# A change to a kernel

A Trainium2 kernel in Tile. Each change is traced through the code before it is run; then its result is given, and at the end why.

## The inputs

From the reference program:

~~~python
kernel_name = 'mk_conv_attn_hybrid_d4_conv_nchw256_e68af1'
~~~

The reference program's inputs, by name, type and shape:

~~~text
x: float32 [4, 256, 32, 32]
L0_conv_norm_g: float32 [256]
L0_conv_norm_b: float32 [256]
L0_conv_in_w: float32 [772, 256]
L0_conv_conv_w: float32 [512, 4]
L0_conv_conv_b: float32 [512]
L0_conv_dt_bias: float32 [4]
L0_conv_A_log: float32 [4]
L0_conv_Dp: float32 [4]
L0_conv_rms_w: float32 [256]
L0_conv_out_w: float32 [256, 256]
L0_conv_se1_w: float32 [64, 256]
L0_conv_se1_b: float32 [64]
L0_conv_se2_w: float32 [256, 64]
L0_conv_se2_b: float32 [256]
L1_conv_g_w: float32 [1, 256]
L1_conv_g_b: float32 [1]
L1_conv_theta_w: float32 [1, 256]
L1_conv_theta_b: float32 [1]
L1_conv_phi_w: float32 [1, 256]
L1_conv_phi_b: float32 [1]
L1_conv_w_w: float32 [256, 1]
L1_conv_w_b: float32 [256]
L1_conv_bn_gamma: float32 [256]
L1_conv_bn_beta: float32 [256]
L2_attn_Wq: float32 [256, 256]
L2_attn_bq: float32 [256]
L2_attn_Wk: float32 [256, 256]
L2_attn_bk: float32 [256]
L2_attn_Wv: float32 [256, 256]
L2_attn_bv: float32 [256]
L2_ffn_Wg: float32 [256, 8]
L2_ffn_bg: float32 [8]
L2_ffn_W1: float32 [8, 256, 1024]
L2_ffn_b1: float32 [8, 1024]
L2_ffn_W2: float32 [8, 1024, 256]
L2_ffn_b2: float32 [8, 256]
L3_attn_W_qk: float32 [2, 256, 256]
L3_attn_b_qk: float32 [2, 256]
L3_attn_W_v: float32 [256, 256]
L3_attn_b_v: float32 [256]
L3_attn_gamma: float32 [256]
L3_attn_beta: float32 [256]
L3_ffn_U_i: float32 [256, 256]
L3_ffn_V_i: float32 [256, 256]
L3_ffn_b_i: float32 [256]
L3_ffn_U_f: float32 [256, 256]
L3_ffn_V_f: float32 [256, 256]
L3_ffn_b_f: float32 [256]
L3_ffn_U_c: float32 [256, 256]
L3_ffn_V_c: float32 [256, 256]
L3_ffn_b_c: float32 [256]
L3_ffn_U_o: float32 [256, 256]
L3_ffn_V_o: float32 [256, 256]
L3_ffn_b_o: float32 [256]
~~~

## The kernel

This version passes the check below. Parts that the changes do not touch are left out, as marked.

~~~python
from contextlib import ExitStack
from types import SimpleNamespace
import concourse.bass as bass
import concourse.tile as tile
from concourse import mybir
from concourse._compat import with_exitstack
from concourse.masks import make_identity, make_lower_triangular, make_upper_triangular
F32 = mybir.dt.float32
BF16 = mybir.dt.bfloat16
I32 = mybir.dt.int32
AF = mybir.ActivationFunctionType
ALU = mybir.AluOpType
AX = mybir.AxisListType
PSUM = bass.MemoryType.PSUM
DRAM = bass.MemoryType.DRAM
P = 128
B = 4
L = 1024
T = B * L
D = 256
C = D // P
W = 512
NBLK = T // W
BPI = L // W
NT = T // P
TPI = L // P
TPB = W // P
EPS = 1e-5
NH = 4
HD = 64
NXBC = 4
DCONV = 4
NSE = 64
E = 8
# ... lines 35 to 38 left out
NE = NT - TPI
EARLY = (2 * NE * P - E * (TW - 1)) // TW
TILES = (2 * T + E * (P - 1)) // TW - EARLY
# ... lines 42 to 71 left out
def _setup(s):
# ... lines 73 to 75 left out
    rows = s.const.tile([P, NROW], F32, name="rows")
# ... lines 77 to 83 left out
    s.ident = s.const.tile([P, P], F32, name="ident")
    make_identity(nc, s.ident)
    s.upper = s.const.tile([P, P], F32, name="upper")
    make_upper_triangular(nc, s.upper, diag=True)
    s.lower = s.const.tile([P, P], F32, name="lower")
    make_lower_triangular(nc, s.lower, diag=False)
    s.ones = s.const.tile([P, P], F32, name="ones")
    nc.vector.memset(s.ones, 1.0)
# ... lines 92 to 94 left out
    s.power = s.const.tile([P, TPI], F32, name="power")
    nc.vector.memset(s.power, -0.5)
    s.xn = s.dram.tile([T + P, D + 2], F32, name="xn")
    s.xn_early = s.dram.tile([NE * P, D + 2], F32, name="xn_early")
    s.acc = s.dram.tile([T + P, D], F32, name="acc")
    zero = s.const.tile([P, D + 2], F32, name="zero")
    nc.gpsimd.memset(zero, 0.0)
    for v in (s.xn, s.acc):
# ... lines 103 to 115 left out
def _normalise(s, pool, dst, src, mv):
    _scaled(s, dst, src, mv, _rstd(s, pool, mv))
def _rstd(s, pool, mv):
    n = mv.shape[1]
    rstd = pool.tile([P, n], F32, name=f"rstd{n}", bufs=3)
    s.nc.gpsimd.tensor_scalar_add(rstd, mv[:, :, 1], EPS)
    s.nc.gpsimd.tensor_tensor(rstd, rstd, s.power[:, :n], ALU.pow)
    return rstd
def _scaled(s, dst, src, mv, rstd):
    for j in range(dst.shape[1]):
        s.nc.vector.tensor_scalar(
            dst[:, j, :], src[:, j, :], mv[:, j, 0:1], rstd[:, j : j + 1],
            ALU.subtract, ALU.mult,
        )
def _turn(s, p, src, k):
    for j in range(src.shape[1]):
        s.nc.tensor.transpose(p[:, j, :], src[:, j, bass.ts(k, P)], s.ident)
def _layer0_and_1(s):
    nc, tc = s.nc, s.tc
    off = DCONV - 1
    with ExitStack() as ctx:
        keep = ctx.enter_context(tc.tile_pool(name="l0_keep", bufs=1))
        w = keep.tile([P, C, NW["w_l0"]], F32, name="w_l0")
        nc.scalar.dma_start(w, s.d["w_l0"].rearrange("(k p) n -> p k n", p=P))
        se2 = keep.tile([NSE, D], F32, name="se2")
        nc.scalar.dma_start(se2, s.d["w_se2"])
        wide = keep.tile([P, 2, D], F32, name="wide")
# ... lines 143 to 145 left out
        v = SimpleNamespace(
            w_zdt=w[:, :, :ZDT], w_xbc=w[:, :, ZDT : ZDT + 512], w_out=w[:, :, 772:1028],
            w_se1=w[:, :, 1028:1092], se2=se2, se2_b=wide[:, 0, :], beta=wide[:, 1, :],
            out_t=keep.tile([P, C, D], F32, name="out_t"),
            w_in=keep.tile([P, C, NSE], F32, name="w_in"),
            three=keep.tile([P, C, 3], F32, name="three"),
            of_x=keep.tile([P, NT, C, 3], F32, name="of_x"),
            of_y=keep.tile([P, NT, 3], F32, name="of_y"),
            xbc=[keep.tile([P, NXBC, off + L], F32, name=f"xbc{b}") for b in range(B)],
            zs=[keep.tile([P, TPI, D], F32, name=f"zs{b}") for b in range(B)],
            dtr=keep.tile([P, NT, NH], F32, name="dtr"),
            ss=keep.tile([P, NT], F32, name="ss"),
        )
        for x in v.xbc:
            nc.gpsimd.memset(x[:, :, :off], 0.0)
        with tc.tile_pool(name="conv", bufs=2, side="right") as conv, ExitStack() as body:
            _project(s, v, keep, conv)
            v.dt, v.decay, v.total, v.tail = v.decays
            s.w_l2 = _weights(s, "w_l2")
            tc.keep_in_program_order(s.w_load)
            pools = SimpleNamespace(
                scan=body.enter_context(tc.tile_pool(name="ssm", bufs=2)),
# ... lines 168 to 171 left out
            for b in range(B):
                for c in range(TPI):
                    _scan(s, v, pools, b, c)
                    _by_channel(s, v, pools, b, c)
                    if b == 0 and c % 2 == 0:
                        _convolve_last(s, v, pools, conv, c // 2)
                    if b == 0 and c == TPI - 1:
                        _out_weights(s, v, pools)
                    if b > 0 and c == 1:
                        held = _attention(s, v, pools, b - 1)
                    if b > 0 and c >= TPI // 2:
                        n = 1 if b == B - 1 else 2
                        for j in range(n * (c - TPI // 2), n * (c - TPI // 2 + 1)):
                            _out(s, v, pools, b - 1, j, held, "p_o")
            beside = [
                lambda j=j: _out(s, v, pools, B - 2, j, held, "ptr") for j in range(TPI // 2, TPI)
            ]
            last = _attention(s, v, pools, B - 1, beside)
            for j in range(TPI):
                _out(s, v, pools, B - 1, j, last, "ptr")
        _layer1(s, v)
def _project(s, v, keep, conv):
    nc, tc = s.nc, s.tc
    off = DCONV - 1
    with ExitStack() as ctx:
        one = ctx.enter_context(tc.tile_pool(name="proj_one", bufs=1))
        pool = ctx.enter_context(tc.tile_pool(name="proj", bufs=2))
        ps = ctx.enter_context(tc.tile_pool(name="proj_ps", bufs=3, space=PSUM))
        turner = one.tile([P, C, 3 + P], F32, name="turner")
        for k in range(C):
            nc.vector.tensor_copy(turner[:, k, 3:], s.ident)
# ... lines 203 to 207 left out
        def load(i):
            b, t0 = divmod(i * W, L)
# ... lines 210 to 212 left out
            for j in range(TPB):
# ... lines 214 to 219 left out
                nc.scalar.copy(s.rows[:, n, :].rearrange("p (k q) -> p k q", k=C), p[:, :, 3:])
                nc.vector.tensor_copy(v.of_x[:, n], p[:, :, :3])
            at = slice(i * TPB, (i + 1) * TPB)
# ... lines 223 to 227 left out
        def turn(i):
            u = pool.tile([P, C, W], F32, name="u")
            for k in range(C):
                p = ps.tile([P, W], F32, name="p_w", bufs=4)
                _turn(s, p.rearrange("p (j t) -> p j t", t=P), held[i], k)
                nc.scalar.activation(
                    u[:, k, :], p, AF.Identity,
                    bias=s.col["norm_b"][:, k : k + 1], scale=s.col["norm_g"][:, k : k + 1],
                )
            held[i] = u
        def project(i):
            u = held.pop(i)
            b, t0 = divmod(i * W, L)
            for j in range(TPB):
# ... lines 242 to 247 left out
                nc.scalar.activation(v.zs[b][:, n, :], p[:, :D], AF.Silu)
                nc.vector.tensor_add(v.dtr[:, b * TPI + n, :], p[:, D:], s.row["dt_bias"])
            for m in range(NXBC):
# ... lines 251 to 255 left out
                nc.scalar.copy(v.xbc[b][:, m, off + t0 : off + t0 + W], p)
        def convolve(b):
            for m in range(NXBC):
                acc = _convolution(
                    s, v, conv, b, m, slice(0, L), s.col["conv_w"], s.col["conv_b"]
                )
                nc.scalar.activation(v.xbc[b][:, m, off:], acc, AF.Silu)
        load(0)
        load(1)
        turn(0)
        for i in range(NBLK):
            if i + 2 < NBLK:
                load(i + 2)
            if i + 1 < NBLK:
                turn(i + 1)
# ... lines 271 to 284 stand in the diff
def _convolution(s, v, conv, b, m, at, w, bias):
    nc = s.nc
    x = v.xbc[b][:, m, :]
    acc = conv.tile([P, L], F32, name="acc")[:, : at.stop - at.start]
    tap = w[:, m * DCONV : (m + 1) * DCONV]
    def shifted(j):
        return x[:, at.start + j : at.stop + j]
    nc.scalar.activation(
        acc, shifted(DCONV - 1), AF.Identity, bias=bias[:, m : m + 1], scale=tap[:, DCONV - 1 :]
    )
    for j in range(DCONV - 1):
        nc.vector.scalar_tensor_tensor(
            acc, shifted(j), tap[:, j : j + 1], acc, ALU.mult, ALU.add
        )
    return acc
def _convolve_last(s, v, pools, conv, m):
    nc = s.nc
    if m == 0:
        v.half_w = pools.out.tile([P, NXBC * DCONV], F32, name="half_w", bufs=1)
        v.half_b = pools.out.tile([P, NXBC], F32, name="half_b", bufs=1)
        nc.gpsimd.tensor_scalar_mul(v.half_w, s.col["conv_w"], 0.5)
        nc.gpsimd.tensor_scalar_mul(v.half_b, s.col["conv_b"], 0.5)
    acc = _convolution(s, v, conv, B - 1, m, slice(W, L), v.half_w, v.half_b)
    dst = v.xbc[B - 1][:, m, _tokens(B - 1, W, L)]
    nc.scalar.activation(dst, acc, AF.Tanh)
    nc.vector.scalar_tensor_tensor(dst, dst, 1.0, acc, ALU.add, ALU.mult)
def _decays(s, keep, pool, ps, dtr):
    nc, tc = s.nc, s.tc
    shape = [P, NT, NH]
    dt = keep.tile(shape, F32, name="dt")
    a = keep.tile(shape, F32, name="a")
    head = keep.tile(shape, F32, name="head")
    total = keep.tile(shape, F32, name="total")
    tail = keep.tile(shape, F32, name="tail")
    e = pool.tile(shape, F32, name="e", bufs=1)
    nc.vector.scalar_tensor_tensor(e, dtr, -1.0, dtr, ALU.mult, ALU.max)
    nc.scalar.activation(e, e, AF.Exp, scale=-1.0)
# ... lines 322 to 329 left out
    nc.vector.scalar_tensor_tensor(den, e1, -1.0, none, ALU.add, ALU.add)
# ... lines 331 to 333 left out
    nc.vector.scalar_tensor_tensor(dt, dtr, 0.0, num, ALU.max, ALU.add)
    na = pool.tile([P, NH], F32, name="na")
    tc.keep_in_program_order(nc.scalar.activation(na, s.row["A_log"], AF.Exp))
    nc.vector.scalar_tensor_tensor(a, dt, -1.0, _bc(na, 1, NT), ALU.mult, ALU.mult)
    flat = a.rearrange("p n h -> p (n h)")
    for mat, dst in ((s.upper, head), (s.ones, total), (s.lower, tail)):
        p = ps.tile([P, ZDT], F32, name="p_z", bufs=2)[:, : NT * NH]
        nc.tensor.matmul(p, mat, flat, start=True, stop=True)
        nc.scalar.activation(dst.rearrange("p n h -> p (n h)"), p, AF.Exp)
    nc.vector.tensor_mul(tail, tail, dt)
    return dt, (a, head), total, tail
def _scan(s, v, pools, b, c):
    nc, pool, ps = s.nc, pools.scan, pools.ps
    (a, head), xbc, zs = v.decay, v.xbc[b], v.zs[b]
    if c == 0:
        v.state = pool.tile([P, NH, HD], F32, name="state")
    state = v.state
    n = b * TPI + c
    t = _tokens(b, c * P, (c + 1) * P)
    bT, cT = xbc[:, 2, t], xbc[:, 3, t]
    ptr = ps.tile([P, 4, P], F32, name="ptr")
    for m in range(3):
        nc.tensor.transpose(ptr[:, m, :], xbc[:, m, t], s.ident)
    nc.tensor.matmul(ptr[:, 3, :], bT, cT, start=True, stop=True)
    xb = pool.tile([P, 3, P], F32, name="xb")
    nc.scalar.copy(xb, ptr[:, :3, :])
    gm = pool.tile([P, P], F32, name="gm")
    nc.vector.tensor_mul(gm, ptr[:, 3, :], s.upper)
    xh = xb[:, :2, :].rearrange("p c (h d) -> p (c h) d", d=HD)
    au = pool.tile([P, NH, P], F32, name="au")
    for h in range(NH):
        nc.scalar.mul(au[:, h, :], s.upper, a[:, n, h : h + 1])
    pd = ps.tile([P, NH, P], F32, name="pd", bufs=1)
# ... lines 367 to 372 left out
    py = ps.tile([P, NH, HD], F32, name="py", bufs=1)
# ... lines 374 to 386 left out
    if c < TPI - 1:
# ... lines 388 to 393 left out
    nc.vector.tensor_mul(zs[:, c, :], zs[:, c, :], y.rearrange("p h d -> p (h d)"))
    sq = pool.tile([P, D], F32, name="sq")
    nc.scalar.activation(sq, zs[:, c, :], AF.Square, accum_out=v.ss[:, n : n + 1])
def _out_weights(s, v, pools):
    nc, pool, ps = s.nc, pools.out, pools.ps
# ... lines 399 to 404 left out
    for m in range(C):
        p = ps.tile([P, W], F32, name="p_o")
        for k in range(C):
            nc.tensor.transpose(p[:, bass.ts(k, P)], v.w_out[:, k, bass.ts(m, P)], s.ident)
        nc.scalar.copy(v.out_t[:, m, :], p[:, :D])
    p = ps.tile([P, W], F32, name="p_o")
    for m in range(C):
        for k in range(C):
            nc.tensor.matmul(
                p[:, bass.ts(m, NSE)], v.out_t[:, k, bass.ts(m, P)], v.w_se1[:, k, :],
                start=k == 0, stop=k == C - 1,
# ... lines 416 to 433 stand in the diff
    def fill(product):
        if beside:
            with s.tc.issue_after(product.ins):
# ... lines 437 to 452 stand in the diff
            p, v.w_in[:, k, :], pooled[:, k : k + 1], start=k == 0, stop=k == C - 1
        )
    fill(mm)
    hdn = pool.tile([NSE, P], F32, name="hdn")
    nc.scalar.activation(
        hdn, p.to_broadcast([NSE, P]), AF.Relu, bias=s.col["se1_b"][:NSE], scale=1.0 / L
    )
    p = small(P, D + C)
    nc.tensor.matmul(p[:, :D], hdn, v.se2, start=True, stop=True)
    for k in range(C):
        mm = nc.tensor.matmul(
            p[:, D + k : D + k + 1], v.se2[:, bass.ts(k, P)], hdn[:, :1], start=True, stop=True
        )
    fill(mm)
    fill(mm)
# ... lines 468 to 470 left out
    nc.scalar.activation(att, att, AF.Tanh, scale=0.5)
    nc.vector.tensor_scalar(att, att, 0.5, 0.5, ALU.mult, ALU.add)
    mine = pool.tile([P, C, 3], F32, name="mine")
    nc.vector.tensor_mul(mine, v.three, _bc(att[:, D:], 2, 3))
    p = small(P, C * 3)
    for m in range(C):
        for k in range(C):
            mm = nc.tensor.matmul(
                p[:, 3 * m : 3 * (m + 1)], v.out_t[:, k, bass.ts(m, P)], mine[:, k, :],
                start=k == 0, stop=k == C - 1,
            )
    fill(mm)
    w = pool.tile([P, C, D + 3], F32, name="w_att")
    nc.vector.tensor_mul(w[:, :, :D], v.w_out, _bc(att[:, :D], 1, C))
    nc.scalar.copy(w[:, :, D:], p.rearrange("p (m i) -> p m i", i=3))
    return w
# ... lines 487 to 503 stand in the diff
    s.m_qk = s.const.tile([P, C, D], F32, name="m_qk")
    s.b_qk = s.const.tile([P, C], F32, name="b_qk")
    def matrix(m):
        p = ps.tile([P, D], F32, name=f"p_q{m}")
        for k in range(C):
            nc.tensor.matmul(
                p, wq[:, k, bass.ts(m, P)], wk[:, k, :], start=k == 0, stop=k == C - 1
            )
        nc.scalar.copy(s.m_qk[:, m, :], p)
    def bias():
        p = ps.tile([P, C], F32, name="p_b")
        for m in range(C):
            for k in range(C):
                nc.tensor.matmul(
                    p[:, m : m + 1], wk[:, k, bass.ts(m, P)], s.col["bq"][:, k : k + 1],
# ... lines 519 to 525 stand in the diff
        pool = ctx.enter_context(tc.tile_pool(name="l1", bufs=1))
# ... lines 527 to 537 stand in the diff
        all3 = new("all3", NT, 3)
        nc.vector.tensor_add(all3, v.of_x[:, :, 0, :], v.of_x[:, :, 1, :])
        nc.vector.tensor_add(all3, all3, v.of_y)
        g = new("g", NT)
        nc.vector.tensor_scalar(g, all3[:, :, 2], s.row["g_b"], 1.0 / L, ALU.add, ALU.mult)
        prod = new("prod", NT)
        nc.vector.scalar_tensor_tensor(
            prod, all3[:, :, 1], s.row["phi_b"], g, ALU.add, ALU.mult
        )
        dot = new("dot", B)
        nc.vector.tensor_reduce(dot, prod.rearrange("p (b n) -> p b n", b=B), AX.X, ALU.add)
# ... lines 549 to 551 left out
        nc.vector.scalar_tensor_tensor(
            y.rearrange("p (b n) -> p b n", b=B),
            all3[:, :, 0].rearrange("p (b n) -> p b n", b=B), s.row["theta_b"],
            _bc(dots, 2, TPI), ALU.add, ALU.mult,
# ... lines 556 to 562 left out
        part = new("part", 1)
        nc.vector.tensor_reduce(part, y, AX.X, ALU.add)
        mean = total("sum", part)
# ... lines 566 to 568 left out
        nc.vector.scalar_tensor_tensor(square, y, 1.0, y, ALU.mult, ALU.mult, accum_out=part2)
        var = total("sum2", part2)
        scale = new("scale", C)
        nc.vector.tensor_scalar(scale, w2, var, EPS, ALU.mult, ALU.add)
        nc.gpsimd.tensor_tensor(scale, scale, s.power[:, :C], ALU.pow)
        nc.gpsimd.tensor_mul(scale, scale, wg)
        p = ps.tile([P, D], F32, name="p_row")
# ... lines 576 to 582 stand in the diff
    nc, tc = s.nc, s.tc
    wv, w_gate, m_qk, b_qk = s.w_l2[:, :, 2 * D : 3 * D], s.w_l2[:, :, 768:776], s.m_qk, s.b_qk
    scale = D**-0.5
    own = s.choice = ExitStack()
    mine = own.enter_context(tc.tile_pool(name="choice", bufs=2))
    one = own.enter_context(tc.tile_pool(name="choice_ps", bufs=1, space=PSUM))
    with ExitStack() as ctx:
        pool = ctx.enter_context(tc.tile_pool(name="l2", bufs=2))
        ps = ctx.enter_context(tc.tile_pool(name="l2_ps", bufs=2, space=PSUM))
# ... lines 592 to 597 left out
        def front(b):
            v = SimpleNamespace(
                u=pool.tile([P, C, L], F32, name="u"), q=pool.tile([P, C, L], F32, name="q"),
                v=pool.tile([P, TPI, D], F32, name="v"),
            )
            un = {}
            def norm(i, parts=1):
                n = b * TPI + i * TPB
                un[i] = pool.tile([P, TPB, D], F32, name="un")
                for lo in range(0, TPB, TPB // parts):
                    at = slice(lo, lo + TPB // parts)
                    mine = s.rows[:, n + at.start : n + at.stop, :]
                    for j in range(TPB // parts):
                        m = n + lo + j
                        nc.vector.scalar_tensor_tensor(
                            mine[:, j, :], s.l1_row, s.l1_y[:, m : m + 1], mine[:, j, :],
                            ALU.mult, ALU.add,
# ... lines 615 to 617 left out
            def turn(i):
                for k in range(C):
                    p = wide()
                    _turn(s, p.rearrange("p (j t) -> p j t", t=P), un[i], k)
                    dst = v.u[:, k, bass.ts(i, W)]
                    if k % 2:
                        nc.vector.tensor_copy(dst, p)
                    else:
                        nc.scalar.copy(dst, p)
            def query(i):
                for m in range(C):
# ... lines 629 to 634 left out
                    nc.scalar.activation(
                        v.q[:, m, bass.ts(i, W)], p, AF.Identity, bias=b_qk[:, m : m + 1]
# ... lines 637 to 651 left out
        def give(first, last, pool=mine, wide=wide):
# ... lines 653 to 658 left out
            def moments(lo, hi):
                mine = s.rows[:, lo:hi, :]
                nc.sync.dma_start(s.acc[lo * P : hi * P, :].rearrange("(j p) d -> p j d", p=P), mine)
                mv = _moments(s, pool, lambda j: mine[:, j, :], hi - lo)
                held[lo] = mv, _rstd(s, pool, mv)
            def scaled(lo, hi):
                _scaled(s, xn[:, lo - first : hi - first, :D], s.rows[:, lo:hi, :], *held[lo])
            def norm(lo, hi):
                moments(lo, hi)
                scaled(lo, hi)
            def turn(lo, hi):
                for k in range(C):
                    p = wide()[:, : (hi - lo) * P]
                    _turn(
                        s, p.rearrange("p (j t) -> p j t", t=P),
                        xn[:, lo - first : hi - first, :D], k,
                    )
                    nc.scalar.copy(xnT[:, k, (lo - first) * P : (hi - first) * P], p)
            def logits(lo, hi):
                at = slice(lo - first, hi - first)
                p = slim()[:, : TPB * E].rearrange("p (j e) -> p j e", e=E)
                for j in range(lo - first, hi - first):
# ... lines 681 to 685 left out
                nc.vector.tensor_add(lg[:, at, :], p[:, at, :], _bc(s.row["bg"], 1, hi - lo))
# ... lines 687 to 701 left out
        def scores(g):
            b, j = divmod(g, TPI)
            v = images[b]
            p = ps.tile([P, BPI, W], F32, name="p_s")
            for h in range(BPI):
# ... lines 707 to 712 left out
            nc.vector.tensor_reduce(top, p, AX.XY, ALU.max)
            nc.vector.tensor_scalar_mul(top, top, -scale)
            pr = pool.tile([P, L], F32, name="pr")
            total = pool.tile([P, 1], F32, name="total", bufs=4)
            nc.scalar.activation(
                pr, p.rearrange("p h w -> p (h w)"), AF.Exp, bias=top, scale=scale,
                accum_out=total,
# ... lines 720 to 722 left out
        def turned(pr):
            prT = pool.tile([P, TPI, P], F32, name="prT")
            for h in range(BPI):
                p = wide()
                for m in range(TPB):
                    nc.tensor.transpose(
                        p[:, bass.ts(m, P)], pr[:, bass.ts(h * TPB + m, P)], s.ident
                    )
                dst = prT[:, h * TPB : (h + 1) * TPB, :].rearrange("p n t -> p (n t)")
                if h % 2:
                    nc.scalar.copy(dst, p)
                else:
                    nc.vector.tensor_copy(dst, p)
            return prT
        def product(g, prT, total):
            p = slim()
            for n in range(TPI):
                nc.tensor.matmul(
                    p, prT[:, n, :], images[g // TPI].v[:, n, :], start=n == 0, stop=n == TPI - 1
                )
            nc.vector.scalar_tensor_tensor(
                s.rows[:, g, :], p, total, s.rows[:, g, :], ALU.mult, ALU.add
# ... lines 745 to 749 left out
        now, before = scores(0), None
        aside, given = [], []
        for g in range(NT):
            b, j = divmod(g, TPI)
# ... lines 754 to 757 left out
            if aside:
                for f in aside.pop(0):
# ... lines 760 to 764 left out
            for _ in range(3 if g > NE else 1):
                if given:
                    given.pop(0)()
# ... lines 768 to 783 left out
def _layer2_experts(s, beside):
    nc, tc, v = s.nc, s.tc, s.plan
    with ExitStack() as ctx:
        pool = ctx.enter_context(tc.tile_pool(name="moe", bufs=2))
        ps = ctx.enter_context(tc.tile_pool(name="moe_ps", bufs=2, space=PSUM))
        s.fetch.pools.append(pool)
# ... lines 790 to 798 left out
        rest = nc.values_load(v.rest[0:1, 0:1], min_val=0, max_val=TILES)
# ... lines 800 to 845 left out
def _of_picks(s, pool, name, values, n):
    nc, v = s.nc, s.plan
    small = pool.tile([P, E], BF16, name=f"{name}_e")
# ... lines 849 to 994 left out
def _plan_constants(s, pool):
# ... lines 996 to 1000 left out
    v.before = pool.tile([P, NT + 1, E], F32, name="before")
# ... lines 1002 to 1007 left out
    v.rest = pool.tile([P, 1], I32, name="rest")
# ... lines 1009 to 1054 left out
    f.weights, f.rows, f.at = weights, rows, at
# ... lines 1056 to 1063 left out
def _expert_tiles(s, pool, ps, tiles, aside=None):
# ... lines 1065 to 1077 left out
    for i, (tab, number) in enumerate(tiles):
# ... lines 1079 to 1092 left out
        for m in range(NHC):
# ... lines 1094 to 1098 left out
            nc.scalar.activation(hT[:, m, :], ph, AF.Gelu, bias=b1[:, m : m + 1])
        if i + 1 < len(tiles):
            xT = turn(f.got[0])
        for j, n in enumerate(places):
# ... lines 1103 to 1108 left out
            tc.keep_in_program_order(
                nc.vector.scalar_tensor_tensor(
                    gate[:, :2], mine[j][:, D:], 1.0, tab.second[:, n, :], ALU.mult, ALU.mult,
                    accum_out=gate[:, 2:],
# ... lines 1113 to 1117 left out
            nc.gpsimd.indirect_dma_start(
                out=s.acc, out_offset=f.at(tab.rows, n), in_=y, in_offset=None,
                compute_op=ALU.add,
            )
def _layer3_attention(s):
# ... lines 1123 to 1125 left out
    with ExitStack() as ctx:
        u, a, lam, b_q = s.u, s.a, s.lam, s.b_q
        keep = ctx.enter_context(tc.tile_pool(name="l3_keep", bufs=1))
        wqT = keep.tile([P, C, D], F32, name="w_q")
        nc.scalar.dma_start(wqT, s.d["w_q"].rearrange("(k p) n -> p k n", p=P))
        bn = keep.tile([P, C, B, nc.vector.BN_STATS_DIM], F32, name="bn_stats")
        for k in range(C):
            nc.gpsimd.tensor_scalar_mul(b_q[:, k, :], s.ones, s.col["b_q"][:, k : k + 1])
        with ExitStack() as body:
            pool = body.enter_context(tc.tile_pool(name="l3", bufs=2))
            ps = body.enter_context(tc.tile_pool(name="l3_ps", bufs=2, space=PSUM))
            def front(b):
                un = pool.tile([P, TPI, D], F32, name="un")
                mine = s.rows[:, b * TPI : (b + 1) * TPI, :]
                for i in range(BPI):
                    at = slice(i * TPB, (i + 1) * TPB)
# ... lines 1142 to 1145 left out
                    for k in range(C):
                        p = ps.tile([P, W], F32, name="p_w")
                        _turn(s, p.rearrange("p (j t) -> p j t", t=P), un[:, at, :], k)
                        dst = u[:, k, b * L + i * W : b * L + (i + 1) * W]
                        if k % 2:
                            nc.vector.tensor_copy(dst, p)
                        else:
                            nc.scalar.copy(dst, p)
                key = pool.tile([P, C, L], F32, name="key")
                total = pool.tile([P, C], F32, name="total")
                for m in range(C):
                    p = ps.tile([P, BPI, W], F32, name="p_k")
                    for i in range(BPI):
                        for k in range(C):
                            nc.tensor.matmul(
                                p[:, i, :], wk[:, k, bass.ts(m, P)],
                                u[:, k, b * L + i * W : b * L + (i + 1) * W],
# ... lines 1163 to 1165 left out
                    nc.vector.tensor_reduce(top, p, AX.XY, ALU.max, negate=True)
                    nc.scalar.activation(
                        key[:, m, :], p.rearrange("p i w -> p (i w)"), AF.Exp, bias=top,
                        accum_out=total[:, m : m + 1],
# ... lines 1170 to 1172 left out
            def back(b, un, key, total):
                kt = pool.tile([P, TPI, D], F32, name="kt")
                for n in range(0, TPI, 2):
                    p = ps.tile([P, W], F32, name="p_w")
                    for i in range(2):
                        for m in range(C):
                            nc.tensor.transpose(
                                p[:, bass.ts(2 * i + m, P)], key[:, m, bass.ts(n + i, P)], s.ident
                            )
                    dst = kt[:, n : n + 2, :].rearrange("p n d -> p (n d)")
                    if n % 4:
                        nc.vector.tensor_copy(dst, p)
                    else:
                        nc.scalar.copy(dst, p)
                ut = pool.tile([P, C, D], F32, name="ut")
                for m in range(C):
                    p = ps.tile([P, D], F32, name="p_d")
                    for n in range(TPI):
                        nc.tensor.matmul(
                            p, un[:, n, bass.ts(m, P)], kt[:, n, :],
                            start=n == 0, stop=n == TPI - 1,
                        )
                    nc.scalar.copy(ut[:, m, :], p)
                for m in range(C):
# ... lines 1197 to 1201 left out
                    nc.vector.scalar_tensor_tensor(
                        lam[:, m, b, :], p, total[:, m : m + 1], s.row["b_v"], ALU.mult, ALU.add
# ... lines 1204 to 1206 left out
            for _ in range(4):
                nc.tensor.matmul(p[:, :D], s.ident, s.rows[:, 0, :], start=True, stop=True)
# ... lines 1209 to 1214 left out
        ps = ctx.enter_context(tc.tile_pool(name="l3_bn_ps", bufs=2, space=PSUM))
        with tc.manual_schedule(engines=IN_ORDER):
            _layer3_first(s, pool, ps, bn, wq, wqT)
def _layer3_first(s, pool, ps, bn, wq, wqT):
# ... lines 1219 to 1221 left out
    p_q = [ps.tile([P, W], F32, name="p_w") for _ in range(C)]
# ... lines 1223 to 1229 left out
    nc.scalar.activation(
        q[:, 0].rearrange("p b t -> p (b t)"), p_q[0], AF.Identity, bias=s.col["b_q"][:, 0:1]
# ... lines 1232 to 1235 left out
    scale = pool.tile([P, C], F32, name="bn_scale", bufs=1)
    nc.gpsimd.tensor_scalar_add(scale, mv[:, :, 1], EPS)
    nc.gpsimd.tensor_tensor(scale, scale, s.power[:, :C], ALU.pow)
    nc.gpsimd.tensor_mul(scale, scale, s.col["gamma"])
    def matrices(b, ms):
        def mm(p):
# ... lines 1242 to 1247 left out
        def out(p):
            nc.scalar.copy(
# ... lines 1250 to 1252 left out
        return mm, out
    def bias(b):
        def mm(p):
            for k in range(C):
                nc.tensor.matmul(
                    p[:, :D], b_q[:, k, :], lam[:, k, b, :], start=k == 0, stop=k == C - 1
                )
        def out(p):
            nc.scalar.copy(s.bias[:, b, :], p[:, :D])
        return mm, out
    mine = s.rows.rearrange("p (b i) d -> p i b d", b=B)[:, 0]
    p_u = [ps.tile([P, 2, D], F32, name="p_u") for _ in range(B // 2)]
# ... lines 1265 to 1267 left out
    between = [matrices(b, [m]) for b in range(B) for m in range(C)]
    def other():
        mm, out = between.pop(0)
        p = ps.tile([P, D], F32, name="p_d")
        mm(p)
        out(p)
    def scaled(b):
        for m in range(C):
            v = lam[:, m, b, :]
            nc.vector.tensor_scalar(
                v, v, mv[:, m, 0:1], scale[:, m : m + 1], ALU.subtract, ALU.mult
            )
            nc.scalar.activation(v, v, AF.Identity, bias=s.col["beta"][:, m : m + 1])
# ... lines 1281 to 1285 left out
    def normalised(first, last):
        at = slice(first, last)
        _normalise(s, pool, un[:, at, :], mine[:, at, :], moments[:, at, :])
    def turned(first, last):
        for k in range(C):
            for b in range(first, last):
                nc.tensor.transpose(p_t[k][:, bass.ts(b, P)], un[:, b, bass.ts(k, P)], s.ident)
# ... lines 1293 to 1301 left out
                p_u[b // 2][:, b % 2, :], q[:, k, b, :], lam[:, k, b, :],
                start=k == 0, stop=k == C - 1,
            )
    added(0)
    added(1)
    rstd = _rstd(s, pool, moments[:, : B // 2, :])
    added(2)
# ... lines 1309 to 1321 stand in the diff
        if k % 2:
# ... lines 1323 to 1329 stand in the diff
    for n, w in (("w_u", s.w_u), ("w_v", s.w_v)):
        nc.scalar.dma_start(w, s.d[n].rearrange("(k p) n -> p k n", p=P))
    for v in (s.w_u, s.w_v, s.row["b_lstm"].unsqueeze(1)):
        io = v.rearrange("p k (j g q) -> p (k j) g q", j=NJ, g=NG)[:, :, 1:, :]
        s.tc.keep_in_program_order(nc.vector.tensor_scalar_mul(io, io, 0.5))
    nc.vector.tensor_scalar_mul(s.w_v, s.w_v, 0.5)
    Q = NG * C * 32
    s.gate_bias = pool.tile([P, Q], F32, name="gate_bias")
    for j in range(NJ):
        at = slice(32 * j, 32 * (j + 1))
        nc.scalar.copy(s.gate_bias[at, :], s.row["b_lstm"][at, j * Q : (j + 1) * Q])
    s.top = pool.tile([P, P], F32, name="top_row")
    nc.vector.tensor_copy(s.top, s.ident[:, 0:1].to_broadcast([P, P]))
    s.pick = pool.tile([P, SG, NJ, 32], F32, name="pick")
    nc.gpsimd.memset(s.pick, 0.0)
    for t in range(SG):
        nc.vector.tensor_copy(
            s.pick[:, t, :, :B],
            s.ident.rearrange("p (j b t) -> p j b t", j=NJ, t=SG)[:, :, :, t],
        )
def _layer3_lstm(s):
    nc, tc = s.nc, s.tc
    w_u, w_v, bias, pick = s.w_u, s.w_v, s.gate_bias, s.pick
    S = C * B
    Q = NG * C * 32
    with ExitStack() as ctx:
        hp = ctx.enter_context(tc.tile_pool(name="lstm_h", bufs=1))
        pool = ctx.enter_context(tc.tile_pool(name="lstm", bufs=3))
        ps = ctx.enter_context(tc.tile_pool(name="lstm_ps", bufs=1, space=PSUM))
        hs = hp.tile([P, L, S], F32, name="hs")
        hv = hs.rearrange("p l (c b) -> p l c b", b=B)
        parts = [slice(g * C * 32, (g + 1) * C * 32) for g in range(NG)]
# ... lines 1362 to 1373 left out
        def applied(i):
# ... lines 1375 to 1377 left out
            for b in range(B):
                n = b * TPI + i
                v = SimpleNamespace()
                def product(h, k, b=b, n=n, v=v):
# ... lines 1382 to 1385 left out
                    nc.tensor.matmul(
                        v.p[:, bass.ts(h, P)], s.u[:, k, bass.ts(n, P)] if k < C else s.top,
                        s.a[:, k, b, bass.ts(h, P)] if k < C else s.bias[:, b, bass.ts(h, P)],
                        start=k == 0, stop=k == C,
                    )
                def add(h, n=n, v=v):
# ... lines 1392 to 1395 left out
                def moments(v=v):
                    nc.vector.bn_aggr(v.mv, v.stats.rearrange("p h d -> p (h d)"))
                    v.rstd = pool.tile([P, 1], F32, name="rstd")
                    nc.gpsimd.tensor_scalar_add(v.rstd, v.mv[:, 1:2], EPS)
                    nc.gpsimd.tensor_tensor(v.rstd, v.rstd, s.power[:, :1], ALU.pow)
                    nc.gpsimd.tensor_mul(v.mv[:, 0:1], v.mv[:, 0:1], v.rstd)
                    nc.gpsimd.tensor_scalar_mul(v.mv[:, 0:1], v.mv[:, 0:1], -1.0)
                def norm(n=n, v=v):
                    v.un = pool.tile([P, D], F32, name="un")
                    nc.scalar.activation(
                        v.un, s.rows[:, n, :], AF.Identity, bias=v.mv[:, 0:1], scale=v.rstd
                    )
                def turn(k, v=v):
                    v.t = aside()[:, :P]
                    nc.tensor.transpose(v.t, v.un[:, bass.ts(k, P)], s.ident)
                def out(k, b=b, v=v):
                    nc.scalar.copy(
# ... lines 1413 to 1416 left out
                steps += [(None, None, f(g, h)) for g in (add, stats) for h in range(2)]
# ... lines 1418 to 1421 left out
        def inputs(i, now=False):
            xg[i] = pool.tile([P, Q], F32, name="xg", bufs=4)
            p = aside()[:, :Q]
            def mm(k):
# ... lines 1426 to 1431 left out
            def out():
                nc.scalar.copy(xg[i], p)
                nc.gpsimd.tensor_add(xg[i], xg[i], bias)
            if now:
                for k in range(C):
                    mm(k)
                nc.vector.tensor_add(xg[i], p, bias)
            return mm, out
        def residual(i):
            held = {}
            part = pool.tile([P, C, B, P], F32, name="part", bufs=2)
            def mm(c, b):
                held[c, b] = aside()[:, :P]
                nc.tensor.transpose(
                    held[c, b], s.rows[:, b * TPI + i, bass.ts(c, P)], s.ident
                )
            def out(c, b):
                nc.scalar.copy(part[:, c, b, :], held[c, b])
            def store(c, b, last):
                dst, h = part[:, c, b, :], hv[:, bass.ts(i, P), c, b]
                if last:
                    nc.vector.scalar_tensor_tensor(dst, h, 0.5, dst, ALU.mult, ALU.add)
                else:
                    half = pool.tile([P, P], F32, name="half")
                    nc.gpsimd.tensor_scalar_mul(half, h, 0.5)
                    nc.gpsimd.tensor_add(dst, dst, half)
                nc.sync.dma_start(s.out[b, c * P : (c + 1) * P, bass.ts(i, P)], part[:, c, b, :])
            return mm, out, store
# ... lines 1460 to 1471 left out
        def begun():
            held = {}
            def first():
                held["mm"], held["out"] = inputs(1)
                held["mm"](0)
            steps = [(first, None, None), (lambda: held["mm"](1), lambda: held["out"](), None)]
            for mm, out in s.rest:
                def product(mm=mm, out=out):
                    held["p"] = aside()
                    mm(held["p"])
# ... lines 1482 to 1484 left out
        for t in range(L):
            i, r = divmod(t, SG)
            if t % P == 0:
                mm_x, out_x, store_x = residual(t // P)
                ahead = applied(t // P + 1) if t // P + 1 < TPI else []
                if t == 0:
                    ahead = begun() + ahead
            mm = out = late = None
            if t == 0:
                pass
            elif i + 2 < L // SG and r in (1, 2):
                if r == 1:
                    mm_g, out_g = inputs(i + 2)
                mm = lambda: mm_g(r - 1)
                out = out_g if r == 2 else None
            elif t % 16 == 5:
                c, b = divmod(t % P // 16, B)
                mm, out = lambda: mm_x(c, b), lambda: out_x(c, b)
            elif ahead:
                mm, out, late = ahead.pop(0)
# ... lines 1505 to 1514 left out
            if t + 1 < L:
                inject(t + 1)
            if mm:
                mm()
# ... lines 1519 to 1532 left out
            nc.vector.tensor_tensor_scan(
                scan, z[:, 0 : 3 * S], z[:, 26 : 26 + 3 * S], 0.0, ALU.mult, ALU.add
# ... lines 1535 to 1559 left out
def conv_attn_hybrid_kernel(ctx: ExitStack, tc: tile.TileContext, d: dict, out: bass.AP):
    s = SimpleNamespace(tc=tc, nc=tc.nc, d=d, out=out)
    s.const = ctx.enter_context(tc.tile_pool(name="const", bufs=1))
    s.dram = ctx.enter_context(tc.tile_pool(name="dram", bufs=1, space=DRAM))
    rows = ExitStack()
    pool = rows.enter_context(tc.tile_pool(name="rows", bufs=1, side="right"))
    s.rows = pool.tile([P, NT, D], F32, name="rows")
# ... lines 1567 to 1569 left out
    with tc.tile_pool(name="plan", bufs=1) as plan, tc.tile_pool(name="moe_in", bufs=1) as first:
# ... lines 1571 to 1578 left out
    pool = ctx.enter_context(tc.tile_pool(name="rows", bufs=1))
    s.rows = pool.tile([P, NT, D], F32, name="rows")
# ... lines 1581 to 1586 left out
    with tc.tile_pool(name="l3_u", bufs=1) as pool:
        s.u = pool.tile([P, C, T], F32, name="u")
        s.a = pool.tile([P, C, B, D], F32, name="a")
        s.bias = pool.tile([P, B, D], F32, name="bias")
# ... lines 1591 to 1622 left out
    rows = {
        **{k: l0[k] for k in ("dt_bias", "A_log", "Dp")},
        **{k: l1[k] for k in ("g_b", "theta_b", "phi_b")},
        "bv": l2["bv"], "bg": moe["bg"], "b_v": l3["b_v"],
        "b_lstm": gates("b")[0],
    }
# ... lines 1629 to 1671 left out
~~~

## The check

Each version is built for the chip and then run in the instruction-level simulator with its race detector on. The run must end, and the outputs must be finite and agree with the reference within bounds. A version can fail by a data race, a semaphore race, a deadlock, NaN or inf, wrong values, a read of memory that it has not written, or a refusal by the build. The simulator fills memory that was never written with NaN and refuses most reads of bytes that still belong to an earlier tile. Tile gives a tile its slot at its first write; tiles of one tag take their slots in the order in which the code first writes them, while other ready work may be reordered; a deadlock over slots is found when the kernel is built.

## Change 1, to the kernel above

~~~diff
--- before.py
+++ after.py
@@ -271,14 +271,13 @@
             project(i)
             if i == NBLK - 1:
                 v.decays = _decays(s, keep, pool, ps, v.dtr)
-            if i % BPI == BPI - 1 and i + 1 < NBLK:
-                convolve(i // BPI)
-            if i == NBLK - BPI:
                 for m in range(NXBC):
                     acc = _convolution(
                         s, v, conv, B - 1, m, slice(0, W), s.col["conv_w"], s.col["conv_b"]
                     )
                     nc.scalar.activation(v.xbc[B - 1][:, m, :W], acc, AF.Silu)
+            if i % BPI == BPI - 1 and i + 1 < NBLK:
+                convolve(i // BPI)
 def _tokens(b, lo, hi):
     off = 0 if b == B - 1 and hi <= W else DCONV - 1
     return slice(off + lo, off + hi)
@@ -416,18 +415,25 @@
             )
     nc.scalar.copy(v.w_in.rearrange("p m n -> p (m n)"), p[:, : C * NSE])
 def _by_channel(s, v, pools, b, c):
-    nc = s.nc
+    nc, pool = s.nc, pools.out
+    if c == 0:
+        v.part = pool.tile([P, C, TPI], F32, name="part")
+    n = b * TPI + c
+    rstd = v.ss[:, n : n + 1]
+    nc.gpsimd.tensor_scalar(rstd, rstd, 1.0 / D, EPS, ALU.mult, ALU.add)
+    nc.gpsimd.tensor_tensor(rstd, rstd, s.power[:, :1], ALU.pow)
+    diag = pool.tile([P, P], F32, name="diag")
+    nc.vector.tensor_scalar_mul(diag, s.ident, rstd)
     p = pools.ps.tile([P, W], F32, name="p_o")[:, :D]
     for k in range(C):
-        nc.tensor.transpose(p[:, bass.ts(k, P)], v.zs[b][:, c, bass.ts(k, P)], s.ident)
-    nc.scalar.copy(
-        v.xbc[b][:, :C, _tokens(b, c * P, (c + 1) * P)], p.rearrange("p (k t) -> p k t", k=C)
-    )
-    if c >= TPI - 2:
-        n = slice(b * TPI, (b + 1) * TPI - 1) if c == TPI - 2 else slice(b * TPI + c, b * TPI + c + 1)
-        rstd = v.ss[:, n]
-        nc.gpsimd.tensor_scalar(rstd, rstd, 1.0 / D, EPS, ALU.mult, ALU.add)
-        nc.gpsimd.tensor_tensor(rstd, rstd, s.power[:, : n.stop - n.start], ALU.pow)
+        nc.tensor.matmul(
+            p[:, bass.ts(k, P)], v.zs[b][:, c, bass.ts(k, P)], diag, start=True, stop=True
+        )
+    for k in range(C):
+        nc.scalar.activation(
+            v.xbc[b][:, k, _tokens(b, c * P, (c + 1) * P)], p[:, bass.ts(k, P)], AF.Identity,
+            accum_out=v.part[:, k, c : c + 1],
+        )
 def _attention(s, v, pools, b, beside=()):
     nc, pool, ps = s.nc, pools.out, pools.ps
     beside = list(beside)
@@ -437,16 +443,8 @@
                 beside.pop(0)()
     def small(*shape):
         return ps.tile([P, W], F32, name="p_o")[: shape[0], : shape[1]]
-    p = small(P, C)
-    for k in range(C):
-        for c in range(TPI):
-            n = b * TPI + c
-            nc.tensor.matmul(
-                p[:, k : k + 1], v.zs[b][:, c, bass.ts(k, P)], v.ss[:, n : n + 1],
-                start=c == 0, stop=c == TPI - 1,
-            )
     pooled = pool.tile([P, C], F32, name="pooled")
-    nc.vector.tensor_copy(pooled, p)
+    nc.vector.tensor_reduce(pooled, v.part, AX.X, ALU.add)
     p = small(NSE, 1)
     for k in range(C):
         mm = nc.tensor.matmul(
@@ -487,17 +485,14 @@
 def _out(s, v, pools, b, j, w, tag):
     nc = s.nc
     n = b * TPI + j
-    rstd = v.ss[:, n : n + 1]
     p = pools.ps.tile([P, W], F32, name="p_y", tag=tag)[:, : D + 3]
     for k in range(C):
         nc.tensor.matmul(
             p, v.xbc[b][:, k, _tokens(b, j * P, (j + 1) * P)], w[:, k, :],
             start=k == 0, stop=k == C - 1,
         )
-    nc.vector.scalar_tensor_tensor(
-        s.rows[:, n, :], p[:, :D], rstd, s.rows[:, n, :], ALU.mult, ALU.add
-    )
-    nc.scalar.activation(v.of_y[:, n, :], p[:, D:], AF.Copy, scale=rstd)
+    nc.vector.tensor_add(s.rows[:, n, :], s.rows[:, n, :], p[:, :D])
+    nc.scalar.copy(v.of_y[:, n, :], p[:, D:])
 def _query_weights(s, ps):
     nc = s.nc
     wq, wk = (s.w_l2[:, :, j * D : (j + 1) * D] for j in range(2))
@@ -519,7 +514,7 @@
                     start=k == 0, stop=k == C - 1,
                 )
         nc.scalar.copy(s.b_qk, p)
-    return [lambda: matrix(0), lambda: matrix(1), bias]
+    return [[lambda: matrix(0)], [], [lambda: matrix(1)]], bias
 def _layer1(s, v):
     nc, tc = s.nc, s.tc
     with ExitStack() as ctx:
@@ -527,11 +522,12 @@
         ps = ctx.enter_context(tc.tile_pool(name="l1_ps", bufs=1, space=PSUM))
         def new(name, *shape):
             return pool.tile([P, *shape], F32, name=name)
-        beside = _query_weights(s, ps)
+        beside, bias = _query_weights(s, ps)
         def summed(dst, values):
             mm = nc.tensor.matmul(dst, s.ones, values, start=True, stop=True)
             with tc.issue_after(mm.ins):
-                beside.pop(0)()
+                for f in beside.pop(0):
+                    f()
         w2, wg = new("w2", C), new("wg", C)
         nc.gpsimd.tensor_mul(w2, s.col["w_w"], s.col["w_w"])
         nc.gpsimd.tensor_mul(wg, s.col["w_w"], s.col["bn_gamma"])
@@ -576,7 +572,9 @@
         for k in range(C):
             diag = new(f"diag{k}", P)
             nc.vector.tensor_scalar_mul(diag, s.ident, scale[:, k : k + 1])
-            nc.tensor.matmul(p[:, bass.ts(k, P)], s.ones, diag, start=True, stop=True)
+            mm = nc.tensor.matmul(p[:, bass.ts(k, P)], s.ones, diag, start=True, stop=True)
+        with tc.issue_after(mm.ins):
+            bias()
         s.l1_row = s.const.tile([P, D], F32, name="l1_row")
         nc.vector.tensor_copy(s.l1_row, p)
 def _layer2_attention(s):
@@ -1309,13 +1307,14 @@
     _scaled(s, un[:, : B // 2, :], mine[:, : B // 2, :], moments[:, : B // 2, :], rstd)
     added(3)
     normalised(B // 2, B)
-    for _ in range(5):
-        other()
+    other()
+    other()
     p_t += [ps.tile([P, W], F32, name="p_w") for _ in range(C)]
     turned(0, B // 2)
     for _ in range(3):
         other()
     turned(B // 2, B)
+    other()
     for k in range(C):
         dst = s.u3_first[:, k, :].rearrange("p (g b t) -> p b g t", b=B, t=SG)
         src = p_t[k].rearrange("p (b g t) -> p b g t", b=B, t=SG)
@@ -1323,7 +1322,7 @@
             nc.vector.tensor_copy(dst, src)
         else:
             nc.scalar.copy(dst, src)
-    s.rest = [bias(b) for b in range(B)]
+    s.rest = between + [bias(b) for b in range(B)]
 def _lstm_constants(s, pool):
     nc = s.nc
     s.w_u, s.w_v = (pool.tile([P, C, NW[n]], F32, name=n) for n in ("w_u", "w_v"))
~~~

### Trace

**Step 1. Hunks in order.**
- `_project`: the first-half convolution of image 3 moves from i == 6 to i == 7, after `_decays`. It touches `xbc[3][:, m, :W]` and conv tag `acc`.
- `_by_channel`: gains tile `part` [P, C, 8], created at c == 0 and held in `v.part`, and tile `diag`. `rstd` is computed per chunk in `v.ss`. The transposes become matmuls by `diag`, and the copy becomes two activations with `accum_out` into `v.part[:, k, c:c+1]`.
- `_attention`: the sixteen pooling matmuls go, and `pooled` becomes a reduction of `v.part`.
- `_out`: loses the scaling by `rstd`.
- `_query_weights` and `_layer1`: `bias` leaves the list and is issued after the last `diag` matmul.
- `_layer3_first`: two of the `other()` calls go, and the rest of `between` joins `s.rest`.

**Step 2. Moved convolution.** NBLK = 8, BPI = 2, so NBLK - BPI = 6 and the new place is i = 7. `project(7)` has by then written `xbc[3][:, m, off+512:off+1024]`. Could that disturb the first half? `_convolution` with `slice(0, W)` reads columns j to 512+j for j up to 3, thus 0..514, and block 6 wrote 3..514. Columns 515 and up belong to block 7. The output goes to `:W`, columns 0..511, so the raw columns 512..514 stay for `_convolve_last`, which reads from W. `acc` rotates as before. The other images convolve at i = 1, 3, 5 as before. Values are unchanged.

**Step 3. The matmul by `diag`.** `zs[:, c, ts(k)]` is [token, channel] and stationary; `diag` is [token, token]. `lhsT.T @ rhs` gives [channel, token] scaled by the rstd of the token, the intended transpose with scale. Both operands are in SBUF and the output is 128 fp32 columns of a PSUM tile. Two `start=True` groups share the bank, and the Trainium skill's PSUM page states that `first_mm` clears written-bits of the whole bank but not data. Does k = 1 harm k = 0? Each group is a single matmul and nothing accumulates afterwards, so the k = 0 data stays.

**Step 4. `rstd` per chunk.** `_scan` writes `v.ss[:, n:n+1]` by `accum_out`, then `_by_channel` of the same n turns it into (ss/D + EPS)^-0.5 in place, once per n. GpSimd touches only SBUF here. `_out` no longer reads `v.ss`, and `_attention` does not either, so no reader sees a value of the wrong kind. `xbc` now carries the scaled value, so `tensor_add` of `p[:, :D]` and the plain copy to `of_y` agree with the earlier `rstd` products, because rstd depends on the token alone.

**Step 5. Which `part` does `_attention` read?** The writer side: `if c == 0: v.part = pool.tile([P, C, TPI], F32, name="part")`, then `accum_out=v.part[:, k, c : c + 1]`. The reader: `nc.vector.tensor_reduce(pooled, v.part, AX.X, ALU.add)`. The caller: `_scan(b, c)`, `_by_channel(b, c)`, then `if b > 0 and c == 1: held = _attention(s, v, pools, b - 1)`.

By hand:
- b = 0, c = 0..7: `v.part` is tile A; columns 0..7 are written for both k. No attention call is made.
- b = 1, c = 0: `v.part` becomes tile B, and column 0 of it is written.
- b = 1, c = 1: `_by_channel` writes column 1 of B. Then `_attention(0)` runs, and `v.part` names B.

The reduction covers [P, 2, 8]. In B only columns 0 and 1 hold data; columns 2..7, for both k, have their first writes at b = 1, c = 2..7, later in program order. Is there a line that keeps A for the call? `_attention` has argument `b` but uses it nowhere in the new pooling, and no line stores A elsewhere. The removed code indexed `n = b * TPI + c`, and that selection of image 0 is gone.

**Step 6. Could scheduling save it?** The reduction comes earlier in the code than the writes of columns 2..7, so those are writes after a read, held behind it. No dependency can make the read wait for them. Hence 12 of the 16 elements per partition are read before any write into this tile. The bytes are either never written, or left from an earlier tile: `_project` has by then closed its `proj_one` and `proj` pools, and the body pools open afterwards. The `bufs` of pools.out stands in lines left out; with one buffer or two the read of B's columns 2..7 is still unwritten for B, since B is a new tile.

**Step 7. The other images.** b = 2, c = 1 repeats the fault, and b = 3 too. `_attention(B - 1)` after the loop reads the tile of image 3 with all eight columns written, so it alone is right. Had the stale bytes been accepted, the pooled values for images 0 to 2 would be wrong anyway, since columns 0 and 1 belong to the next image.

**Step 8. Layer 1.** The list has three entries, `[matrix0]`, `[]`, `[matrix1]`, so three `summed` calls can pop. Two `total` calls are printed; the call for `dots` is in lines left out. `bias` follows the loop's last `mm` and writes `s.b_qk`, which `_layer2_attention` reads later.

**Step 9. Layer 3.** `between` starts with B*C = 8 entries; 2 + 3 + 1 = 6 are taken, leaving two, which `begun` runs in the scan through `s.rest`. The body of `matrices.mm` is left out, so whether it reads `wqT` of `l3_keep`, closed by then, cannot be told. It comes much later than Step 5.

**Step 10. Forecast.** The read of the half-filled `part` tile at b = 1, c = 1 is certain on every schedule and comes first. It should appear as a read of unwritten or foreign bytes. If those bytes happen to be virgin, the read is of unwritten bytes rather than foreign ones, which is the lesser chance.

Verdict before the run: it reads memory that it has not written, or goes out of bounds (chance of passing: 3 in 100).

### Result

The version read memory that it had not written, or went out of bounds.

~~~text
RuntimeError: Attempt to read data for sbuf tensor part_1540 (id: 231) accessed memory that's potentially conflicting with
  - u_822 (line 229, id: 113)
~~~

## Trying a fix

Step 5 found this: `part_1540` is the new image's tile, read where only columns 0 and 1 are written; the message names `u_822` as the conflicting tensor on those bytes. The repair must keep each image's sums until `_attention(b)`, so one tile indexed by `b` is used.

~~~diff
--- before.py
+++ after.py
@@ -417,6 +417,6 @@
 def _by_channel(s, v, pools, b, c):
     nc, pool = s.nc, pools.out
-    if c == 0:
-        v.part = pool.tile([P, C, TPI], F32, name="part")
+    if b == 0 and c == 0:
+        v.part = pool.tile([P, B, C, TPI], F32, name="part", bufs=1)
     n = b * TPI + c
     rstd = v.ss[:, n : n + 1]
@@ -433,5 +433,5 @@
         nc.scalar.activation(
             v.xbc[b][:, k, _tokens(b, c * P, (c + 1) * P)], p[:, bass.ts(k, P)], AF.Identity,
-            accum_out=v.part[:, k, c : c + 1],
+            accum_out=v.part[:, b, k, c : c + 1],
         )
 def _attention(s, v, pools, b, beside=()):
@@ -445,5 +445,5 @@
         return ps.tile([P, W], F32, name="p_o")[: shape[0], : shape[1]]
     pooled = pool.tile([P, C], F32, name="pooled")
-    nc.vector.tensor_reduce(pooled, v.part, AX.X, ALU.add)
+    nc.vector.tensor_reduce(pooled, v.part[:, b], AX.X, ALU.add)
     p = small(NSE, 1)
     for k in range(C):
~~~

Each reduction now reads sixteen sums that all eight chunks of its own image wrote earlier in program order, and no second tile competes for a slot. The tile takes 256 bytes per partition, a small addition. The greater risk was hidden behind this fault: the two entries of `between` now run from `s.rest` in the scan, and likely read a weight whose pool `l3_keep` has closed by then. Chance of passing: 62 in 100.

The patched version passed the check.

The pass confirms the cause of Step 5, and the patched version was not run on a chip. The patch cures the fault: each image's sums keep their own place, and the hunks of layers 1 and 3 stay. It gives up the fresh tile per image for one allocation. A tile per image, looked up by `b`, should also do if two of them can be live at once, since image 1's tile is first written before image 0's is reduced; that was not run, and the line with the buffers of `pools.out` is left out. The forecast's doubt about `l3_keep` was a guess at left-out lines; the run showed no such fault.

## Why change 1 failed

The check refuses most reads of bytes that still belong to an earlier tile, this `tensor_reduce` of `part` among them; that rule comes from the simulator. Before the change, pooling took `v.zs[b]` and `v.ss[:, n : n + 1]` with `n = b * TPI + c`, so the index itself selected the finished image. A chip would be harmed too (not run): the code sums image 1's first two columns with stale bytes into image 0's pooling.

The trace in hindsight. The forecast was right. Step 5 decided it, by running the loop by hand up to the first call of `_attention`, and step 6 closed off any rescue by scheduling. The message fits step 6's "left from an earlier tile" and not its "never written". Steps 6, 8 and 9 rested partly on left-out lines: the buffers of `pools.out`, the `dots` call and the body of `matrices`. The patched version keeps the edits of steps 8 and 9, so its pass shows that neither doubt led to a failure in this check, though the left-out lines stay unseen.

To carry over. When a per-image accumulator becomes a fresh tile held under one attribute, check every reader that runs for the previous image: run the loop to the call with `b - 1` and see which tile the name then holds and how many of its columns are written.
